# Relational graph convolution: per-relation neighbour means over normalised, rectified node features

A Trainium2 kernel in raw Bass, and a series of changes to it. Each change is traced through the code, then its result is given.

Node rows are normalised and passed through ReLU, and the edges are handled in 801 tiles, three to a group and five groups to an iteration. For each group DVE builds one-hot matrices, PE multiplies the gathered rows by them into one bank of `acc`, and DVE adds the result into an SBUF `ring` at a place read from `at_i`. Blocks of 116 nodes follow two iterations behind: `make_block` joins the sums with the nodes' own rows, PE applies the eight relation weights into `fin` and the root weight into `zp`, and DVE scales the products by inverse counts and adds them into `x_all`. ACT, DVE and PE run the same iterations, seven static ones, a loop and an `end()`, and counting semaphores order every hand-over. `check_order` raises `flag` for inputs that the fast path cannot place, and a general path then runs.

## The inputs

The reference program's inputs, by name, type and shape:

~~~text
x: float32 [6250, 128]
src: int32 [106250]
dst: int32 [106250]
edge_type_8: int32 [106250]
L0_gnn_W: float32 [8, 128, 128]
L0_gnn_W_root: float32 [128, 128]
L0_gnn_bias: float32 [128]
~~~

## The kernel

This version passes the check below. Parts that the changes do not touch are left out, as marked.

~~~python
from contextlib import ExitStack
from math import ceil, floor, sqrt
import numpy as np
import concourse.bass as bass
from concourse import mybir
P = 128
F = 128
R = 8
N = 6250
E = 106250
WHOLE = 48
SPARE = 5
RAW = P + SPARE
TILES = WHOLE + ceil((E - WHOLE * P) / RAW)
GT = 3
GROUPS = 5
IT = GT * GROUPS
BLK = 116
ITERS = ceil(TILES / IT)
BLOCKS = ceil(N / BLK)
LAG = 2
GALL = ceil(TILES / GT)
ENDG = (ITERS - 1) * GROUPS
LASTB = range(BLOCKS - LAG - 1, BLOCKS)
ENDB = LASTB[0] - 1
ENDI = ITERS - 2
EARLY = ENDI * GROUPS
LASTN = N - (BLOCKS - 1) * BLK
LC = N // P
REST = N - P * LC
REST_CUTS = (0, REST // 16 * 16, REST)
NORM_CUTS = [0, 4] + list(range(10, 47, 6)) + [LC + 1]
NORM_STEPS = len(NORM_CUTS) - 1
LOADS = 6
CH = BLOCKS // LOADS
BLK_CUTS = (0, BLK // 16 * 16, BLK)
RING = 5
LIVE = 4
SEG = BLK * R
RC = 126
RG = RC // GT
CHUNKS = ceil(TILES / RC)
ROWS_L = TILES - (CHUNKS - 1) * RC
PAD_DST = N
PAD_TYPE = 31
EPS = 1e-5
NODES_PER_TILE = N * RAW / E
FLAT = 6.0
def start_of(t):
    return t * P if t <= WHOLE else WHOLE * P + (t - WHOLE) * RAW
# ... lines 51 to 54 left out
EDGES_L = E - start_of(TILES - 1)
WINDOWS = [window(j) for j in range(GT)]
WINN = WINDOWS[-1][1]
WIN = WINN * R
OHW = max(b - a for a, b in WINDOWS) * R
SPAN = RING * BLK
TRASH = ceil(BLOCKS * SEG / P) * P
INV_STEPS = 3
ADDS = R + 1
VW = F + 4
XG = 8
AHEAD = LAG + 3
STATICS = LAG + 5
ZERO_CUTS = [0, 3200, 4800, 6400, 8000, 2 * R * (SPAN + WINN)]
ZERO_STEPS = len(ZERO_CUTS) - 1
H_STORES = 16 * (NORM_STEPS + len(REST_CUTS) - 1)
NODE_BITS = 13
NOWHERE = 1023
HOLE = float(NOWHERE << NODE_BITS)
LOOPS = 16
SLOTS = 32
ABOVE = 4096.0
LOOP_FLAG = 1024.0
PARTS = ((0, 1), (1, 2), (3, 2), (5, 2))
CHECKS = 4 * len(PARTS) + 5
RAW_TILES = ceil(E / P)
RAW_LAST = E - (RAW_TILES - 1) * P
assert WINN == 32 and BLOCKS == ITERS and GALL * GT == TILES and GALL == ENDG + 2 and CH * LOADS == BLOCKS
assert XG * GT > IT and XG <= 2 * GROUPS and N < 1 << NODE_BITS and WHOLE >= XG * GT and RC % GT == 0 and ROWS_L % GT == 0
def rgcn(nc, x, src, dst, etype, w, w_root, bias, out):
    f32, bf16, i32 = mybir.dt.float32, mybir.dt.bfloat16, mybir.dt.int32
    ALU, ACT, AX = mybir.AluOpType, mybir.ActivationFunctionType, mybir.AxisListType
    table = nc.dram_tensor("h_table", [N, F], f32, kind="Internal").ap()
    sums = nc.dram_tensor("segment_sums", [TRASH + P, VW], f32, kind="Internal").ap()
    with ExitStack() as ctx:
        def sb(name, shape, dt=f32):
            return ctx.enter_context(nc.sbuf_tensor(name, shape, dt))
        def pb(name, shape, dt=f32):
            return ctx.enter_context(nc.psum_tensor(name, shape, dt))
        def sem(name):
            return ctx.enter_context(nc.semaphore(name))
# ... lines 96 to 137 left out
        idx = sb("idx", [P, IT], i32)
        hg = sb("hg", [P, 2 * IT, F])
        onehot = sb("onehot", [P, IT, OHW])
        loophot = sb("loophot", [GT * SLOTS, GROUPS, WIN], bf16)
        ring = sb("ring", [P, 2, R, SPAN + WINN])
        blk = sb("blk", [P, R, BLK])
        own_part = sb("own_part", [P, R, BLK])
        cnt_row = sb("cnt_row", [1, R, BLK])
        cnt = sb("cnt", [BLK, R])
        unflag = sb("unflag", [BLK, R])
        cnt1 = sb("cnt1", [BLK, R])
        inv = sb("inv", [BLK, R])
        h_own = sb("h_own", [P, F])
# ... lines 151 to 192 left out
        g_row = sb("g_row", [P, 1])
        g_s = hg[:, :, :].rearrange("p s f -> p (s f)")[:, 0:R * VW].rearrange("p (r v) -> p r v", r=R)
        g_c = sb("g_c", [P, R])
        acc = pb("acc", [P, GROUPS, 2, 256])
        fin = pb("fin", [P, 2, 512])
        zp = pb("zp", [P, 512])
        cntT = zp[0:BLK, P:P + R]
        ownT = zp[:, 256:256 + BLK]
        src0_in, consts_in = sem("src0_in"), sem("consts_in")
        edges_in = [sem("src_in"), sem("dst_in"), sem("type_in")]
        x_in = [sem(f"x_in{c}") for c in range(NORM_STEPS)]
        pads, ident_made, iota_made, laps_made, low_made, rows_made = (
            sem("pads"), sem("ident_made"), sem("iota_made"), sem("laps_made"), sem("low_made"), sem("rows_made"))
# ... lines 206 to 242 left out
        block = ctx.enter_context(nc.Block())
        def static(i, value=0):
            return isinstance(i, int) and i == value
        def tiles_in(i, q):
            return GT if not isinstance(i, int) else max(0, min(GT, TILES - i * IT - q * GT))
        def block_of(i, lag):
            return i - lag if not isinstance(i, int) or 0 <= i - lag < BLOCKS else None
        def slot_at(i):
            return IT if isinstance(i, int) and i in (1, 3) else 0
        def uses_of(i):
            return (i // 2 + 1) if isinstance(i, int) and i < AHEAD - 1 else i - 1
        def from_x(i, q):
            return isinstance(i, int) and i * GROUPS + q < XG
        def part_at(i, q, step_i, step_q):
            if not isinstance(i, int) or q != step_q or not (i - step_i) % 2 or not 1 <= i - step_i <= 2 * len(PARTS) - 3:
                return None
            return (i - step_i + 1) // 2
        def terms_before(b):
            return (ADDS - 1) * b + (max(0, b - ENDB) if isinstance(b, int) else 0)
        def settled(eng):
            eng.sem_inc(passed, 1)
        def run_iterations(eng, iteration, end, before_loop=lambda: None):
            for i in range(0, STATICS):
                iteration(i)
            before_loop()
            with eng.Fori(STATICS, ENDI) as i:
                iteration(i)
            end()
        acc_flat = acc[:, :, :, :].rearrange("p q a w -> p (q a w)")
        leadT = acc_flat[0:RC, 1024:1024 + CHUNKS]
        baseT = acc_flat[:, 2048:2048 + CHUNKS * RG]
        fin_flat = fin[:, :, :].rearrange("p a w -> p (a w)")
# ... lines 275 to 282 left out
            def rows_of(v, t, rows, chunks, w, step=RAW):
                ap = [[step, rows], [1, w]] if chunks is None else [[step, rows], [RC * step, chunks], [1, w]]
                return bass.AP(v.tensor, start_of(t), ap)
# ... lines 286 to 444 left out
        def _(act):
# ... lines 446 to 456 left out
            def typed_offsets(c):
                nc.scalar.activation(e_rows[:, 2, c, 0:RAW], e_rows_i[:, 2, c, 0:RAW], ACT.Identity,
                                     bias=minus_base[:, c:c + 1], scale=float(WINN)).then_inc(type_conv, 1)
# ... lines 460 to 488 left out
            def keys_to_float(part):
                c0, n = PARTS[part]
                act.wait_ge(key_i_ready, part + 1)
                nc.scalar.activation(key_f[:, c0 * RC:(c0 + n) * RC], key_i[:, 0:n * RC], ACT.Copy).then_inc(key_ready, 1)
            words_to_sbuf(0)
            keys_to_float(0)
            def tile_h(q):
                act.wait_ge(t_norm_ready, q + 1)
                for t in range(q * GT, (q + 1) * GT):
                    nc.scalar.activation(hg[:, t, :], hg[:, t, :], ACT.Relu, bias=t_nmr[:, t:t + 1],
                                         scale=t_rstd[:, t:t + 1]).then_inc(t_h_ready, 1)
            def stage(g, q, ahead):
                act.wait_ge(group_summed, g + 1)
                settled(act)
                nc.scalar.activation(idx[:, q * GT:(q + 1) * GT], src_i[:, bass.ds((g + ahead) * GT, GT)],
                                     ACT.Copy).then_inc(idx_ready, 1)
            def own(b):
                if static(b):
                    act.wait_ge(h_blocks_in, 16 * (LOADS * (len(BLK_CUTS) - 1) + 1))
                else:
                    act.wait_ge(own_T, b)
                settled(act)
                nc.scalar.activation(h_own[0:BLK, :], h_all[0:BLK, bass.ds(b, 1), :].rearrange("p a f -> p (a f)"),
                                     ACT.Copy).then_inc(own_h, 1)
            def own_to_sbuf(b):
                act.wait_ge(own_T, b + 1)
                if not static(b):
                    act.wait_ge(z_root, b)
                    settled(act)
                    act.wait_ge(own_part_made, b)
                settled(act)
                nc.scalar.activation(hT[:, :], ownT, ACT.Copy).then_inc(own_sb, 1)
            def slot_of(b):
                return bass.ds((b % RING) * BLK, BLK)
            def take_counts(b, slot):
                act.wait_ge(summed, b + 1)
                if not static(b):
                    act.wait_ge(cnt_T, b)
                settled(act)
                nc.scalar.activation(cnt_row[:, :, :], ring[0:1, 1, :, slot], ACT.Copy).then_inc(cnt_taken, 1)
            def counts_to_sbuf(b):
                act.wait_ge(cnt_T, b + 1)
                if not static(b):
                    act.wait_ge(inv_step, INV_STEPS * b)
                settled(act)
                nc.scalar.activation(cnt[:, :], cntT, ACT.Copy).then_inc(cnt_sb, 1)
            def clear(b, slot, a):
                if a:
                    act.wait_ge(cnt_taken, b + 1)
                    settled(act)
                    act.wait_ge(own_part_made, b + 1)
                else:
                    act.wait_ge(blk_made, b + 1)
                settled(act)
                nc.scalar.activation(ring[:, a, :, slot], zeros[:, :].rearrange("p (r n) -> p r n", r=R),
                                     ACT.Copy).then_inc(slot_clear, 1)
            def iteration(i):
                b = block_of(i, LAG)
                slot = slot_of(b) if b is not None else None
                for q in range(GROUPS):
                    g = i * GROUPS + q
                    if from_x(i, q):
                        if g + 1 < XG:
                            tile_deviations(g + 1)
                        tile_h(g)
                    if static(i) and q == 1:
                        for c in range(1, CHUNKS):
                            typed_offsets(c)
                        act.wait_ge(zeros_made, 1)
                    g = g - 1
                    if not isinstance(g, int) or (AHEAD - 1) * GROUPS <= g < GALL - GROUPS:
                        stage(g, (q - 1) % GROUPS, GROUPS)
                    elif (AHEAD - 3) * GROUPS <= g < (AHEAD - 2) * GROUPS:
                        stage(g, (q - 1) % GROUPS, 2 * GROUPS)
                    if b is not None:
                        if q == 1:
                            own(b)
                        if q == 2:
                            take_counts(b, slot)
                        if q == 3:
                            own_to_sbuf(b)
                        if q == 4:
                            counts_to_sbuf(b)
                            clear(b, slot, 1)
                            clear(b, slot, 0)
                    if part_at(i, q, 1, 2) is not None:
                        words_to_sbuf(part_at(i, q, 1, 2))
                    if part_at(i, q, 1, 4) is not None:
                        keys_to_float(part_at(i, q, 1, 4))
            def end():
                b1, b2, b3 = LASTB
                stage(EARLY - 1, GROUPS - 1, GROUPS)
                own(ENDB)
                stage(EARLY, 0, GROUPS)
                take_counts(ENDB, slot_of(ENDB))
                stage(EARLY + 1, 1, GROUPS)
                own_to_sbuf(ENDB)
                counts_to_sbuf(ENDB)
                for b in LASTB:
                    own(b)
                    own_to_sbuf(b)
                    take_counts(b, slot_of(b))
                    counts_to_sbuf(b)
            def all_sources():
                act.wait_ge(src_ready, len(PARTS))
            run_iterations(act, iteration, end, all_sources)
            act.wait_ge(flag_ready, 1)
            general = act.value_load(flag[0:1, 0:1], min_val=0, max_val=1)
            with act.If(general):
                def block_h(b, n):
# ... lines 599 to 603 left out
                    act.wait_ge(g_own_T, b + 1)
                    nc.scalar.activation(hT[:, 0:n], zp[:, 0:n], ACT.Copy).then_inc(g_own_sb, 1)
                    act.wait_ge(g_T, b + 1)
                    settled(act)
                    for r in range(R):
                        at = (r % (R // 2)) * BLK
                        nc.scalar.activation(blk[:, r, 0:n], fin[:, r // (R // 2), at:at + n], ACT.Copy).then_inc(g_means_sb, 1)
                block_h(0, BLK)
                with act.Fori(1, BLOCKS - 1) as b:
# ... lines 613 to 615 left out
        def _(dve):
# ... lines 617 to 620 left out
            def clear_ring(step):
                nc.vector.memset(ring_flat[:, ZERO_CUTS[step]:ZERO_CUTS[step + 1]], 0.0).then_inc(ring_cleared, 1)
# ... lines 623 to 627 left out
            def moments(k):
                dve.wait_ge(x_in[k], 16 * (len(REST_CUTS) if k == NORM_STEPS - 1 else 1))
                for c in range(NORM_CUTS[k], NORM_CUTS[k + 1]):
                    last = nc.vector.bn_stats(stats[:, c, :], x_all[:, c, :])
# ... lines 632 to 688 left out
            def prep_done():
                dve.wait_ge(prep_step, steps[0])
# ... lines 691 to 755 left out
            def loop_keys(part):
                c0, n = PARTS[part]
                dve.wait_ge(loops_T, part + 1)
                nc.vector.tensor_scalar(loop_key[:, c0 * RG:(c0 + n) * RG], loopsT[:, 0:n * RG],
                                        -1.0, ABOVE, ALU.mult, ALU.add).then_inc(loop_key_ready, 1)
            check_steps = [0]
            def checked(instruction):
                check_steps[0] += 1
                return instruction.then_inc(check_step, 1)
            def checks_done():
                dve.wait_ge(check_step, check_steps[0])
# ... lines 767 to 805 left out
            def windows_in_ring():
                dve.wait_ge(low_made, 1)
                dve.wait_ge(base_ready, 1)
                nc.vector.tensor_tensor(dev[:, :], base[:, 0:GALL], low[:, 0:GALL], ALU.subtract).then_inc(near_step, 1)
                dve.wait_ge(near_step, 1)
                nc.vector.tensor_scalar(near[:, :], dev[:, :], 0.0, float(LIVE * BLK - WINN), ALU.max,
                                        ALU.min).then_inc(near_step, 1)
                dve.wait_ge(near_step, 2)
                nc.vector.tensor_scalar(near[:, EARLY:], near[:, EARLY:], float(BLK), None, ALU.max).then_inc(near_step, 1)
                dve.wait_ge(near_step, 3)
                nc.vector.tensor_tensor(near[:, :], near[:, :], low[:, 0:GALL], ALU.add).then_inc(near_step, 1)
                dve.wait_ge(laps_made, 1)
                dve.wait_ge(near_step, 4)
                nc.vector.tensor_scalar(laps[:, :], near[:, :], laps_at[:, 0:1], None, ALU.is_ge).then_inc(laps_ready, 1)
            def places():
                dve.wait_ge(laps_T, 1)
                nc.vector.scalar_tensor_tensor(out=at_i[:, :], in0=lapsT, scalar=-float(SPAN), in1=near[0:1, :],
                                               op0=ALU.mult, op1=ALU.add).then_inc(at_ready, 1)
                dve.wait_ge(at_ready, 1)
                dve.wait_ge(ring_cleared, ZERO_STEPS)
            by_node = iota[:, :].rearrange("p (r n) -> p r n", r=R)
            def onehots(i, q, n, between):
                g = i * GROUPS + q
                if not static(i):
                    dve.wait_ge(group_summed, g - GROUPS + 1)
                for j in range(n):
                    t = q * GT + j
                    a, e = WINDOWS[j]
                    nc.vector.tensor_scalar(onehot[:, t, 0:(e - a) * R].rearrange("p (r n) -> p r n", r=R), by_node[:, :, a:e],
                                            key_f[:, bass.ds(i * IT + t, 1)], None,
                                            ALU.is_equal).then_inc(onehot_ready, 1)
                    if between:
                        between.pop(0)()
                nc.vector.tensor_scalar(loophot[:, q, :], iota[0:GT * SLOTS, :], loop_key[:, bass.ds(g, 1)], None,
                                        ALU.is_equal).then_inc(loophot_ready, 1)
            def add_group(g, q, n, cleared_slots):
                start = dve.value_load(at_i[0:1, bass.ds(g, 1)], min_val=0, max_val=SPAN - 1)
                at = bass.ds(start, WINN)
                if cleared_slots is not None:
                    dve.wait_ge(slot_clear, cleared_slots)
                if not static(g):
                    dve.wait_ge(group_added, g)
                dve.wait_ge(group_summed, g + 1)
                nc.vector.tensor_tensor(ring[:, :, :, at], ring[:, :, :, at],
                                        acc[:, q, :, :].rearrange("p a (r n) -> p a r n", r=R),
                                        ALU.add).then_inc(group_added, 1)
            def finish_sums(b, groups):
                dve.wait_ge(group_added, groups)
                def fold():
                    k = b // RING
                    nc.vector.tensor_tensor(ring[:, :, :, 0:WINN], ring[:, :, :, 0:WINN], ring[:, :, :, SPAN:],
                                            ALU.add).then_inc(fold_done, 1)
                    dve.wait_ge(fold_done, 2 * k + 1)
                    if isinstance(b, int) and b + RING >= BLOCKS:
                        return
                    nc.vector.memset(ring[:, :, :, SPAN:], 0.0).then_inc(fold_done, 1)
                    dve.wait_ge(fold_done, 2 * k + 2)
                    settled(dve)
                if not isinstance(b, int):
                    with dve.If((b % RING) == 0):
                        fold()
                elif b % RING == 0:
                    fold()
                dve.sem_inc(summed, 1)
            def make_block(b):
                slot = bass.ds((b % RING) * BLK, BLK)
                dve.wait_ge(own_sb, b + 1)
                settled(dve)
                nc.vector.scalar_tensor_tensor(out=own_part[:, :, :], in0=ring[:, 1, :, slot], scalar=LOOP_FLAG / 2,
                                               in1=hT[:, :].unsqueeze(1).to_broadcast([P, R, BLK]),
                                               op0=ALU.is_ge, op1=ALU.mult).then_inc(own_part_made, 1)
                if not static(b):
                    dve.wait_ge(z_high, b)
                    settled(dve)
                dve.wait_ge(own_part_made, b + 1)
                settled(dve)
                nc.vector.tensor_tensor(blk[:, :, :], ring[:, 0, :, slot], own_part[:, :, :], ALU.add).then_inc(blk_made, 1)
            def inverse_counts(b):
                def without_flag():
                    dve.wait_ge(cnt_sb, b + 1)
                    nc.vector.tensor_scalar(unflag[:, :], cnt[:, :], LOOP_FLAG / 2, 1.0 - LOOP_FLAG, ALU.is_ge,
                                            ALU.mult).then_inc(inv_step, 1)
                def at_least_one():
                    dve.wait_ge(inv_step, INV_STEPS * b + 1)
                    nc.vector.scalar_tensor_tensor(out=cnt1[:, :], in0=cnt[:, :], scalar=1.0, in1=unflag[:, :],
                                                   op0=ALU.max, op1=ALU.add).then_inc(inv_step, 1)
                def inverse():
                    if not static(b):
                        dve.wait_ge(y_ready, b)
                    dve.wait_ge(inv_step, INV_STEPS * b + 2)
                    settled(dve)
                    nc.vector.reciprocal(inv[:, :], cnt1[:, :]).then_inc(inv_step, 1)
                return [without_flag, at_least_one, inverse]
            def add_terms(b, terms):
                x_b = x_all[0:BLK, bass.ds(b, 1), :].rearrange("p a f -> p (a f)")
                def term(k):
                    def step():
                        done = y_ready if k == ADDS - 1 else term_added
                        if k == 0:
                            if static(b):
                                dve.wait_ge(x_blocks_in, 16 * (LOADS * (len(BLK_CUTS) - 1) + 1))
                            dve.wait_ge(z_root, b + 1)
                            nc.vector.tensor_tensor(x_b, zp[0:BLK, 0:F], x_b, ALU.add).then_inc(done, 1)
                            return
                        r = k - 1
                        if r == 0:
                            dve.wait_ge(z_low, b + 1)
                            dve.wait_ge(inv_step, INV_STEPS * (b + 1))
                        if r == R // 2:
                            dve.wait_ge(z_high, b + 1)
                        dve.wait_ge(term_added, terms_before(b) + k)
                        at = (r % (R // 2)) * F
                        nc.vector.scalar_tensor_tensor(out=x_b, in0=fin[0:BLK, r // (R // 2), at:at + F],
                                                       scalar=inv[:, r:r + 1], in1=x_b,
                                                       op0=ALU.mult, op1=ALU.add).then_inc(done, 1)
                    return step
                return [term(k) for k in terms]
            def iteration(i):
                b, done = block_of(i, LAG), block_of(i, LAG + 1)
                for q in range(GROUPS):
                    g = i * GROUPS + q
                    between = []
                    if done is not None:
                        if q == 1:
                            between = inverse_counts(done)
                        if q >= 2:
                            between = add_terms(done, range((q - 2) * 3, (q - 1) * 3))
                    if tiles_in(i, q):
                        onehots(i, q, tiles_in(i, q), between)
                    for step in between:
                        step()
                    if isinstance(g, int) and g + 2 < XG:
                        tile_moments(g + 2)
                    if isinstance(g, int) and g + 1 < XG:
                        tile_scales(g + 1)
                    if static(i):
                        if q == 0:
                            windows_in_ring()
                        if q == 1:
                            places()
                    if not (isinstance(g, int) and (g < 2 or g - 2 >= GALL)):
                        at = (i - 1, q + 3) if q < 2 else (i, q - 2)
                        add_group(g - 2, at[1], tiles_in(*at), 2 * (done + 1) if q == 2 and done is not None else None)
                    if q == 1 and b is not None:
                        finish_sums(b, min(i * GROUPS, GALL) if isinstance(i, int) else i * GROUPS)
                    if q == 3 and b is not None:
                        make_block(b)
                    if part_at(i, q, 0, 0) is not None:
                        run_ends(part_at(i, q, 0, 0))
                    if part_at(i, q, 0, 1) is not None:
                        ranks_and_words(part_at(i, q, 0, 1))
                    if part_at(i, q, 0, 2) is not None:
                        loops_differ(part_at(i, q, 0, 2))
                    if part_at(i, q, 0, 3) is not None:
                        spare_into_hole(part_at(i, q, 0, 3), 0)
                        spare_into_hole(part_at(i, q, 0, 3), 1)
                    if part_at(i, q, 0, 4) is not None:
                        spare_into_hole(part_at(i, q, 0, 4), 2)
                        spare_into_hole(part_at(i, q, 0, 4), 3)
                    if part_at(i, q, 1, 0) is not None:
                        spare_into_hole(part_at(i, q, 1, 0), 4)
                    if part_at(i, q, 1, 1) is not None:
                        loop_tops(part_at(i, q, 1, 1))
                    if part_at(i, q, 1, 2) is not None:
                        extremes(part_at(i, q, 1, 2))
                    if part_at(i, q, 1, 3) is not None:
                        split_words(part_at(i, q, 1, 3))
                    if part_at(i, q, 1, 4) is not None:
                        loop_keys(part_at(i, q, 1, 4))
                    if static(i, 0) and q == 3:
                        loops_differ(0)
                    if static(i, 0) and q == 4:
                        extremes(0)
            def check_order():
# ... lines 980 to 1003 left out
                checked(nc.vector.tensor_tensor(row_bad[:, :, :], row_bad[:, :, :],
                                                row_ok[:, :].unsqueeze(1).to_broadcast([RC, 4, CHUNKS]), ALU.mult))
                checks_done()
                checked(nc.vector.tensor_reduce(ext[0:RC, c1:c1 + 1], row_bad[:, :, :], AX.XY, ALU.max))
                cols.append((0.5, ALU.is_gt))
                for values, op, limit in ((dev[:, :], ALU.max, LIVE * BLK - WINN + 0.5), (dev[:, :], ALU.min, -0.5),
                                          (dev[:, EARLY:], ALU.min, BLK - 0.5), (base[:, 0:1], ALU.max, 0.5)):
                    c = len(cols)
                    checked(nc.vector.tensor_reduce(ext[:, c:c + 1], values, AX.X, op))
                    cols.append((limit, ALU.is_gt if op == ALU.max else ALU.is_lt))
                assert len(cols) == CHECKS
                checks_done()
                for c, (limit, cmp) in enumerate(cols):
                    last = nc.vector.tensor_scalar(bad[:, c:c + 1], ext[:, c:c + 1], limit, None, cmp)
                checked(last)
                checks_done()
                nc.vector.tensor_reduce(bad1[:, :], bad[:, :], AX.X, ALU.max).then_inc(bad_ready, 1)
                dve.wait_ge(key_ready, len(PARTS))
                dve.wait_ge(loop_key_ready, len(PARTS))
            def in_turn(steps):
                for step in steps:
                    step()
            def add_last_terms(b):
                x_b = x_all[0:BLK, b, :]
                dve.wait_ge(z_root, b + 1)
                nc.vector.tensor_tensor(x_b, zp[0:BLK, 0:F], x_b, ALU.add).then_inc(term_added, 1)
                dve.wait_ge(z_low, b + 1)
                dve.wait_ge(inv_step, INV_STEPS * (b + 1))
                for r in range(R):
                    z = fin[0:BLK, r // (R // 2), (r % (R // 2)) * F:(r % (R // 2) + 1) * F]
                    if r == R // 2:
                        dve.wait_ge(z_high, b + 1)
                    if r == 0:
                        dve.wait_ge(y_ready, b)
                        nc.vector.tensor_scalar(even[:, :], z, inv[:, r:r + 1], None, ALU.mult).then_inc(term_added, 1)
                    else:
                        to = x_b if r % 2 else even[:, :]
                        dve.wait_ge(term_added, terms_before(b) + r)
                        nc.vector.scalar_tensor_tensor(out=to, in0=z, scalar=inv[:, r:r + 1], in1=to,
                                                       op0=ALU.mult, op1=ALU.add).then_inc(term_added, 1)
                dve.wait_ge(term_added, terms_before(b + 1))
                nc.vector.tensor_tensor(x_b, even[:, :], x_b, ALU.add).then_inc(y_ready, 1)
            def end():
                b1, b2, b3 = LASTB
                onehots(ENDI, 0, GT, [])
                add_group(EARLY - 2, 3, GT, None)
                onehots(ENDI, 1, GT, inverse_counts(ENDB - 1))
                add_group(EARLY - 1, 4, GT, None)
                finish_sums(ENDB, EARLY)
                finish_sums(b1, EARLY)
                onehots(ENDI, 2, GT, add_terms(ENDB - 1, range(0, 3)))
                add_group(EARLY, 0, GT, 2 * ENDB)
                make_block(ENDB)
                onehots(ENDI, 3, GT, add_terms(ENDB - 1, range(3, 6)))
                add_group(EARLY + 1, 1, GT, None)
                in_turn(add_terms(ENDB - 1, range(6, ADDS)))
                onehots(ENDI, 4, GT, inverse_counts(ENDB))
                for q in range(2):
                    onehots(ITERS - 1, q, GT, [])
                add_last_terms(ENDB)
                add_group(EARLY + 2, 2, GT, None)
                make_block(b1)
                add_group(EARLY + 3, 3, GT, None)
                in_turn(inverse_counts(b1))
                dve.wait_ge(bad_sum, 1)
                nc.vector.tensor_scalar(flag[:, :], badT, 1.0, None, ALU.min).then_inc(flag_ready, 1)
                add_last_terms(b1)
                add_group(EARLY + 4, 4, GT, None)
                finish_sums(b2, ENDG)
                make_block(b2)
                in_turn(inverse_counts(b2))
                add_group(ENDG, 0, GT, None)
                add_last_terms(b2)
                add_group(ENDG + 1, 1, GT, None)
                finish_sums(b3, GALL)
                make_block(b3)
                in_turn(inverse_counts(b3))
                add_last_terms(b3)
            run_iterations(dve, iteration, end, check_order)
            dve.wait_ge(flag_ready, 1)
            general = dve.value_load(flag[0:1, 0:1], min_val=0, max_val=1)
            with dve.If(general):
                def chained(ins, k):
                    ins.then_inc(g_step, 1)
# ... lines 1088 to 1092 left out
                TILE_STEPS = 6
                def edge_tile(t):
# ... lines 1095 to 1107 left out
                    key = g_seg[:, 0:1]
                    nc.vector.tensor_scalar(g_key[:, :], ones[:, :], key, None, ALU.mult).then_inc(g_keys, 1)
                    dve.wait_ge(g_spread, t + 1)
                    nc.vector.tensor_scalar(g_eq[:, :], fin[:, 0, 0:P], key, None, ALU.is_equal).then_inc(g_eq_ready, 1)
                    dve.wait_ge(g_eq_ready, t + 1)
                    chained(nc.vector.tensor_tensor(g_before[:, :], g_eq[:, :], g_low[:, :], ALU.mult), s0 + 2)
# ... lines 1114 to 1118 left out
                    nc.vector.scalar_tensor_tensor(out=g_put[:, :], in0=g_col[:, 1:2], scalar=g_col[:, 2:3],
                                                   in1=g_row[:, :], op0=ALU.mult, op1=ALU.add).then_inc(g_put_written, 1)
                    dve.wait_ge(g_put_written, t + 1)
                    dve.wait_ge(g_summed, t + 1)
                    settled(dve)
                    nc.vector.tensor_copy(g_v[:, :], fin[:, 1, 0:VW]).then_inc(g_put_ready, 1)
                edge_tile(0)
                with dve.Fori(1, RAW_TILES - 1) as t:
# ... lines 1127 to 1145 left out
        def _(pe):
# ... lines 1147 to 1177 left out
            def count_laps():
                pe.wait_ge(laps_ready, 1)
                nc.tensor.matmul(lapsT, ones[:, 0:1], laps[:, :], start=True, stop=True).then_inc(laps_T, 1)
            def sums_of(i, q, n):
                g = i * GROUPS + q
                if not static(i):
                    pe.wait_ge(group_added, g - GROUPS + 1)
                both = acc[:, q, :, :].rearrange("p a (r n) -> p a r n", r=R)
                for j in range(n):
                    t = q * GT + j
                    a, e = WINDOWS[j]
                    hot = onehot[:, t, 0:(e - a) * R]
                    pe.wait_ge(onehot_ready, i * IT + t + 1)
                    slot = slot_at(i) + t
                    if from_x(i, q):
                        pe.wait_ge(t_h_ready, i * IT + t + 1)
                    else:
                        pe.wait_ge(gathered[slot], 16 * uses_of(i))
                    nc.tensor.matmul(both[:, 0, :, a:e], hg[:, slot, :], hot.rearrange("p (r n) -> p r n", r=R),
                                     start=(j == 0), stop=(j == n - 1), skip_group_check=True)
                    halves = hot.bitcast(bf16).rearrange("p (r n h) -> p r n h", r=R, h=2)[:, :, :, 1]
                    nc.tensor.matmul(both[:, 1, :, a:e], ones_bf[:, :], halves,
                                     start=False, stop=False, skip_group_check=True)
                pe.wait_ge(loophot_ready, g + 1)
                nc.tensor.matmul(acc[:, q, 1, :], flags_bf[:, :], loophot[:, q, :],
                                 start=False, stop=True, skip_group_check=True).then_inc(group_summed, 1)
            def own_transpose(b):
                pe.wait_ge(own_h, b + 1)
                if not static(b):
                    pe.wait_ge(term_added, terms_before(b - 1) + 1)
                nc.tensor.transpose(ownT, h_own[0:BLK, :], ident[0:BLK, 0:BLK]).then_inc(own_T, 1)
            def count_transposes(b):
                pe.wait_ge(cnt_taken, b + 1)
                pe.wait_ge(own_sb, b + 1)
                settled(pe)
                for r in range(R):
                    last = nc.tensor.transpose(cntT[:, r:r + 1], cnt_row[:, r, :], ident[0:1, 0:1])
                last.then_inc(cnt_T, 1)
            def relations(b, r0, r1, done):
                if r0 == 0:
                    pe.wait_ge(blk_made, b + 1)
                if not static(b) and r0 % (R // 2) == 0:
                    if r0 == 0:
                        pe.wait_ge(term_added, terms_before(b - 1) + R // 2 + 1)
                    else:
                        pe.wait_ge(y_ready, b)
                for r in range(r0, r1):
                    at = (r % (R // 2)) * F
                    last = nc.tensor.matmul(fin[0:BLK, r // (R // 2), at:at + F], blk[:, r, :], w_sb[:, r, :],
                                            start=True, stop=True)
                if done is not None:
                    last.then_inc(done, 1)
            def root(n, first_one):
                nc.tensor.matmul(zp[0:n, 0:F], hT[:, 0:n], wr_sb[:, :], start=first_one, stop=False)
                return nc.tensor.matmul(zp[0:n, 0:F], ones[0:1, 0:n], bias_sb[:, :], start=False, stop=True)
            def root_of(b):
                pe.wait_ge(cnt_sb, b + 1)
                root(BLK, True).then_inc(z_root, 1)
            def iteration(i):
                b, done = block_of(i, LAG), block_of(i, LAG + 1)
                for q in range(GROUPS):
                    n = tiles_in(i, q)
                    if part_at(i, q, 1, 3) is not None:
                        pe.wait_ge(words_sb, part_at(i, q, 1, 3) + 1)
                    if part_at(i, q, 2, 0) is not None:
                        pe.wait_ge(loop_key_ready, part_at(i, q, 2, 0) + 1)
                    if n:
                        sums_of(i, q, n)
                    if static(i) and q == 0:
                        count_laps()
                    if static(i, 2) and q == 0:
                        pe.wait_ge(at_ready, 1)
                        pe.wait_ge(consts_in, 48)
                    if q == 0 and done is not None:
                        relations(done, R // 2 - 1, R // 2, z_low)
                        root_of(done)
                    if q == 1 and done is not None:
                        relations(done, R // 2, R, z_high)
                    if b is not None:
                        if q == 2:
                            own_transpose(b)
                        if q == 3:
                            count_transposes(b)
                        if q == 4:
                            relations(b, 0, R // 2 - 1, None)
                    if part_at(i, q, 1, 1) is not None:
                        pe.wait_ge(group_added, i * GROUPS + q - 2)
                        word_transposes(part_at(i, q, 1, 1))
                    if part_at(i, q, 1, 3) is not None:
                        pe.wait_ge(group_added, i * GROUPS + q - 2)
                        loop_transposes(part_at(i, q, 1, 3))
            def check_sum():
                pe.wait_ge(loop_key_ready, len(PARTS))
            def end():
                b1, b2, b3 = LASTB
                sums_of(ENDI, 0, GT)
                relations(ENDB - 1, R // 2 - 1, R // 2, z_low)
                root_of(ENDB - 1)
                sums_of(ENDI, 1, GT)
                relations(ENDB - 1, R // 2, R, z_high)
                own_transpose(ENDB)
                sums_of(ENDI, 2, GT)
                count_transposes(ENDB)
                sums_of(ENDI, 3, GT)
                relations(ENDB, 0, R // 2, z_low)
                root_of(ENDB)
                sums_of(ENDI, 4, GT)
                relations(ENDB, R // 2, R, z_high)
                own_transpose(b1)
                count_transposes(b1)
                relations(b1, 0, R // 2, z_low)
                root_of(b1)
                pe.wait_ge(bad_ready, 1)
                pe.wait_ge(group_added, EARLY + 3)
                nc.tensor.matmul(badT, bad1[:, :], ones[:, 0:1], start=True, stop=True).then_inc(bad_sum, 1)
                relations(b1, R // 2, R, z_high)
                own_transpose(b2)
                count_transposes(b2)
                sums_of(ITERS - 1, 0, GT)
                relations(b2, 0, R // 2, z_low)
                root_of(b2)
                relations(b2, R // 2, R, z_high)
                own_transpose(b3)
                sums_of(ITERS - 1, 1, GT)
                count_transposes(b3)
                relations(b3, 0, R // 2, z_low)
                root_of(b3)
                relations(b3, R // 2, R, z_high)
            run_iterations(pe, iteration, end, check_sum)
            pe.wait_ge(flag_ready, 1)
            general = pe.value_load(flag[0:1, 0:1], min_val=0, max_val=1)
            with pe.If(general):
                with pe.Fori(0, RAW_TILES) as t:
                    pe.wait_ge(g_keys, t + 1)
                    nc.tensor.matmul(fin[:, 0, 0:P], g_key[:, :], ident[:, :], start=True, stop=True).then_inc(g_spread, 1)
                    pe.wait_ge(g_eq_ready, t + 1)
                    pe.wait_ge(g_gathered, 16 * (t + 1))
                    nc.tensor.matmul(fin[:, 1, 0:VW], g_eq[:, :], g_h[:, :], start=True, stop=True).then_inc(g_summed, 1)
                def block_out(b, n):
                    pe.wait_ge(g_own, b + 1)
                    nc.tensor.transpose(zp[:, 0:n], h_own[0:n, :], ident[0:n, 0:n]).then_inc(g_own_T, 1)
                    pe.wait_ge(g_means, b + 1)
                    for r in range(R):
# ... lines 1321 to 1331 left out
_INS = ["x", "src", "dst", "edge_type_8", "L0_gnn_W", "L0_gnn_W_root", "L0_gnn_bias"]
def kernel(**inputs):
# ... lines 1334 to 1337 left out
    for name in _INS:
        a = np.ascontiguousarray(inputs[name])
        arrays[f"in_{name}"] = a
        args.append(nc.dram_tensor(f"in_{name}", a.shape, mybir.dt.from_np(a.dtype), kind="ExternalInput").ap())
    out = nc.dram_tensor("out_0", (N, F), mybir.dt.float32, kind="ExternalOutput").ap()
# ... lines 1343 to 1346 left out
~~~

## The check

Each version is built for the chip and then run in the instruction-level simulator with its race detector on. The run must end, and the outputs must be finite and agree with the reference within bounds. A version can fail by a data race (a PSUM bank conflict among them), a semaphore race, a deadlock, NaN or inf, wrong values, a read of memory that it has not written, or a refusal by the build. The simulator fills memory that was never written with NaN and refuses most reads of bytes that still belong to an earlier tile.

## Change 1, to the kernel above

~~~diff
--- before.py
+++ after.py
@@ -141,7 +141,6 @@
         loophot = sb("loophot", [GT * SLOTS, GROUPS, WIN], bf16)
         ring = sb("ring", [P, 2, R, SPAN + WINN])
         blk = sb("blk", [P, R, BLK])
-        own_part = sb("own_part", [P, R, BLK])
         cnt_row = sb("cnt_row", [1, R, BLK])
         cnt = sb("cnt", [BLK, R])
         unflag = sb("unflag", [BLK, R])
@@ -196,6 +195,7 @@
         acc = pb("acc", [P, GROUPS, 2, 256])
         fin = pb("fin", [P, 2, 512])
         zp = pb("zp", [P, 512])
+        own_part = fin[:, 0, 0:R // 2 * BLK].rearrange("p (r n) -> p r n", r=R // 2)
         cntT = zp[0:BLK, P:P + R]
         ownT = zp[:, 256:256 + BLK]
         src0_in, consts_in = sem("src0_in"), sem("consts_in")
@@ -511,11 +511,10 @@
                 nc.scalar.activation(h_own[0:BLK, :], h_all[0:BLK, bass.ds(b, 1), :].rearrange("p a f -> p (a f)"),
                                      ACT.Copy).then_inc(own_h, 1)
             def own_to_sbuf(b):
-                act.wait_ge(own_T, b + 1)
                 if not static(b):
                     act.wait_ge(z_root, b)
                     settled(act)
-                    act.wait_ge(own_part_made, b)
+                act.wait_ge(own_part_made, 2 * b + 2)
                 settled(act)
                 nc.scalar.activation(hT[:, :], ownT, ACT.Copy).then_inc(own_sb, 1)
             def slot_of(b):
@@ -536,9 +535,9 @@
                 if a:
                     act.wait_ge(cnt_taken, b + 1)
                     settled(act)
-                    act.wait_ge(own_part_made, b + 1)
+                    act.wait_ge(own_part_made, 2 * b + 2)
                 else:
-                    act.wait_ge(blk_made, b + 1)
+                    act.wait_ge(blk_made, 2 * b + 2)
                 settled(act)
                 nc.scalar.activation(ring[:, a, :, slot], zeros[:, :].rearrange("p (r n) -> p r n", r=R),
                                      ACT.Copy).then_inc(slot_clear, 1)
@@ -869,17 +868,20 @@
                 dve.sem_inc(summed, 1)
             def make_block(b):
                 slot = bass.ds((b % RING) * BLK, BLK)
-                dve.wait_ge(own_sb, b + 1)
-                settled(dve)
-                nc.vector.scalar_tensor_tensor(out=own_part[:, :, :], in0=ring[:, 1, :, slot], scalar=LOOP_FLAG / 2,
-                                               in1=hT[:, :].unsqueeze(1).to_broadcast([P, R, BLK]),
-                                               op0=ALU.is_ge, op1=ALU.mult).then_inc(own_part_made, 1)
-                if not static(b):
-                    dve.wait_ge(z_high, b)
-                    settled(dve)
-                dve.wait_ge(own_part_made, b + 1)
-                settled(dve)
-                nc.vector.tensor_tensor(blk[:, :, :], ring[:, 0, :, slot], own_part[:, :, :], ALU.add).then_inc(blk_made, 1)
+                dve.wait_ge(own_T, b + 1)
+                for half, z_done in ((0, z_low), (1, z_high)):
+                    rs = slice(half * (R // 2), (half + 1) * (R // 2))
+                    if half == 0 and not static(b):
+                        dve.wait_ge(term_added, terms_before(b - 1) + R // 2 + 1)
+                    if half == 1:
+                        dve.wait_ge(blk_made, 2 * b + 1)
+                    nc.vector.scalar_tensor_tensor(out=own_part, in0=ring[:, 1, rs, slot], scalar=LOOP_FLAG / 2,
+                                                   in1=ownT.unsqueeze(1).to_broadcast([P, R // 2, BLK]),
+                                                   op0=ALU.is_ge, op1=ALU.mult).then_inc(own_part_made, 1)
+                    if not static(b):
+                        dve.wait_ge(z_done, b)
+                    dve.wait_ge(own_part_made, 2 * b + half + 1)
+                    nc.vector.tensor_tensor(blk[:, rs, :], ring[:, 0, rs, slot], own_part, ALU.add).then_inc(blk_made, 1)
             def inverse_counts(b):
                 def without_flag():
                     dve.wait_ge(cnt_sb, b + 1)
@@ -1053,8 +1055,8 @@
                 finish_sums(b1, EARLY)
                 onehots(ENDI, 2, GT, add_terms(ENDB - 1, range(0, 3)))
                 add_group(EARLY, 0, GT, 2 * ENDB)
+                onehots(ENDI, 3, GT, add_terms(ENDB - 1, range(3, 6)))
                 make_block(ENDB)
-                onehots(ENDI, 3, GT, add_terms(ENDB - 1, range(3, 6)))
                 add_group(EARLY + 1, 1, GT, None)
                 in_turn(add_terms(ENDB - 1, range(6, ADDS)))
                 onehots(ENDI, 4, GT, inverse_counts(ENDB))
@@ -1215,12 +1217,9 @@
                 last.then_inc(cnt_T, 1)
             def relations(b, r0, r1, done):
                 if r0 == 0:
-                    pe.wait_ge(blk_made, b + 1)
-                if not static(b) and r0 % (R // 2) == 0:
-                    if r0 == 0:
-                        pe.wait_ge(term_added, terms_before(b - 1) + R // 2 + 1)
-                    else:
-                        pe.wait_ge(y_ready, b)
+                    pe.wait_ge(blk_made, 2 * b + 2)
+                if not static(b) and r0 == R // 2:
+                    pe.wait_ge(y_ready, b)
                 for r in range(r0, r1):
                     at = (r % (R // 2)) * F
                     last = nc.tensor.matmul(fin[0:BLK, r // (R // 2), at:at + F], blk[:, r, :], w_sb[:, r, :],
~~~

The change replaces the SBUF buffer `own_part` with a half-size view of `fin` bank 0, has `make_block` work in two halves reading `ownT` directly, and renumbers the waits. Two things are to be checked: whether `fin` bank 0 and the `zp` bank are touched by one engine at a time around `make_block`, and whether every wait on `own_part_made` and `blk_made` matches two increments per block.

`own_part` takes columns 0 to 463 of the first of `fin`'s two banks, where PE puts relations 0 to 3. Block 0 finds no products there; before half 0 of a later block writes it, DVE waits for `terms_before(b - 1) + R // 2 + 1`: the root term and r = 0 to 3 of block `b - 1`, of which r = 0 waited for `z_low`. PE returns to the bank in `relations(b, 0, ...)`, behind `blk_made` at `2 * b + 2`. In `end()` terms 3 to 5 now precede `make_block(ENDB)`, so its 8 * 49 + 5 = 397 is reached. In `zp`, `own_T` releases DVE's two reads, `own_part_made` at `2 * b + 2` then releases ACT's copy, and `own_sb` releases `count_transposes`. Each bank has one user at a time.

Each half increments both semaphores once, so block b ends at 2b + 2. The adds wait for 2b + 1 and 2b + 2, and half 1 waits for `blk_made` at 2b + 1 before overwriting `own_part`. `clear` and `relations` wait for 2b + 2, which covers both halves. `z_low` and `z_high` at b protect the halves of `blk`.

Verdict: it passes the check.

Result: the version passed the check.

## Change 2, on top of change 1

~~~diff
--- before.py
+++ after.py
@@ -511,10 +511,9 @@
                 nc.scalar.activation(h_own[0:BLK, :], h_all[0:BLK, bass.ds(b, 1), :].rearrange("p a f -> p (a f)"),
                                      ACT.Copy).then_inc(own_h, 1)
             def own_to_sbuf(b):
+                act.wait_ge(own_T, b + 1)
                 if not static(b):
                     act.wait_ge(z_root, b)
-                    settled(act)
-                act.wait_ge(own_part_made, 2 * b + 2)
                 settled(act)
                 nc.scalar.activation(hT[:, :], ownT, ACT.Copy).then_inc(own_sb, 1)
             def slot_of(b):
@@ -1055,8 +1054,8 @@
                 finish_sums(b1, EARLY)
                 onehots(ENDI, 2, GT, add_terms(ENDB - 1, range(0, 3)))
                 add_group(EARLY, 0, GT, 2 * ENDB)
+                make_block(ENDB)
                 onehots(ENDI, 3, GT, add_terms(ENDB - 1, range(3, 6)))
-                make_block(ENDB)
                 add_group(EARLY + 1, 1, GT, None)
                 in_turn(add_terms(ENDB - 1, range(6, ADDS)))
                 onehots(ENDI, 4, GT, inverse_counts(ENDB))
~~~

The change makes `own_to_sbuf` wait on `own_T` instead of `own_part_made`, and puts `make_block(ENDB)` in `end()` before the `onehots` call carrying terms 3 to 5. Two things are to be checked: whether ACT's read of `ownT` and PE's write of `cntT` stay apart from `make_block`'s reads of `ownT`, and whether the `term_added` count awaited by `make_block(ENDB)` is reached by instructions issued before it.

`own_transpose(b)` increments `own_T` once, and two readers of `ownT` now wait for that same value, `b + 1`: `make_block(b)` on DVE and `own_to_sbuf(b)` on ACT. ACT's other wait, `z_root` at b, concerns block `b - 1`, and for block 0 `static(b)` skips it. So in iteration 2, once `own_T` is 1, DVE's reads and ACT's copy of `zp[:, 256:256 + BLK]` are both free to run. They cover 128 partitions of one bank. The Trainium skill's PSUM page counts two engines reading one bank and quadrant together as a collision that returns wrong data. `count_transposes` waits only for `cnt_taken` and `own_sb`, so PE's write of `cntT` in that bank is not ordered behind DVE's reads either.

`make_block(ENDB)` holds a second fault. It awaits 8 * 49 + 5 = 397 on `term_added`, while terms 0 to 2 of block 49 bring it to 395 and terms 3 and 4 stand behind it on DVE. That stop belongs to block 50; the unordered reads of `zp` already occur at block 0.

Verdict: it fails with a data race.

Result: the version failed with a data race.

~~~text
PsumBankConflict: PSUM bank conflict (core 0): Activation READ(zp) and the earlier DVE READ(zp) both use PSUM bank 7, partitions 0-31, and nothing orders them: the earlier instruction is DVE instruction #336 and engine Activation is only synchronized with DVE instructions through #325. Two engines may not access one 2048-byte PSUM bank within the same 32-partition quadrant at the same time, reads included and whether or not their bytes overlap (here partitions 0-127 on DVE and 0-127 on Activation): the bank is one single-ported RAM per partition and the hardware does not arbitrate. On trn2 the NEFF runs to completion and NRT reports TRAINIUM_NC_ERROR_TYPE_PSUM_COLLISION (NRT_EXEC_COMPLETED_WITH_ERR, code 1004), a colliding read can return corrupted data and a colliding Activation or DVE write is mostly dropped; measured for every pairing of a PE write, an Activation read or write and a DVE read or write in one block, clean across quadrants and across banks. Order the two with a semaphore wait, or put them on different banks. (neuron-cc's scheduler fences such pairs, in a pass concourse does not run; Tile serializes the accesses to each PSUM bank.)
[cut]
~~~

## Change 3, on top of change 1

~~~diff
--- before.py
+++ after.py
@@ -1055,8 +1055,8 @@
                 finish_sums(b1, EARLY)
                 onehots(ENDI, 2, GT, add_terms(ENDB - 1, range(0, 3)))
                 add_group(EARLY, 0, GT, 2 * ENDB)
+                make_block(ENDB)
                 onehots(ENDI, 3, GT, add_terms(ENDB - 1, range(3, 6)))
-                make_block(ENDB)
                 add_group(EARLY + 1, 1, GT, None)
                 in_turn(add_terms(ENDB - 1, range(6, ADDS)))
                 onehots(ENDI, 4, GT, inverse_counts(ENDB))
@@ -1211,6 +1211,7 @@
             def count_transposes(b):
                 pe.wait_ge(cnt_taken, b + 1)
                 pe.wait_ge(own_sb, b + 1)
+                pe.wait_ge(own_part_made, 2 * b + 2)
                 settled(pe)
                 for r in range(R):
                     last = nc.tensor.transpose(cntT[:, r:r + 1], cnt_row[:, r, :], ident[0:1, 0:1])
~~~

The change puts `make_block(ENDB)` in `end()` before the `onehots` call carrying terms 3 to 5, and adds a wait on `own_part_made` to `count_transposes`. Two things are to be checked: whether `count_transposes(b)` waits only for DVE work that does not itself depend on it, and whether the `term_added` count that `make_block(ENDB)` awaits is reached by terms issued before it.

`count_transposes(b)` already waits for `own_sb` at b + 1 in the line above, and `own_to_sbuf(b)` makes that increment only behind its own wait for `own_part_made` at `2 * b + 2`. The added wait is therefore already satisfied when PE comes to it. What `make_block(b)` needs from PE is `own_T` at b + 1 and `z_low` and `z_high` at b, all issued earlier on PE's queue. No circle forms at this place.

`make_block(ENDB)` is block 50, and its half 0 waits for `term_added` at 8 * 49 + 5 = 397. Blocks 0 to 48 give 392, and terms 0 to 2 of block 49, carried by `onehots(ENDI, 2, ...)`, make 395. Terms 3 and 4, which would give 396 and 397, are carried by `onehots(ENDI, 3, ...)`, now behind the wait on the same in-order DVE queue. DVE waits for itself. `own_part_made` stays at 100 while ACT's `own_to_sbuf(50)` needs 102; `own_sb` stays at 50 while PE needs 51; `flag_ready` never comes. The kernel cannot end.

Verdict: it deadlocks.

Result: the version deadlocked.

~~~text
DeadlockException: Deadlock detected!
simulate(): machine quiescent with 6 timeline(s) still parked — deadlock:
  Core 0: DVE waits for an instruction of its own.
  The program has branches, so an instruction said to be still to come may never run.
  Core 0: DVE is stuck at I-3202 (TensorScalarPtr, kernel.py:878): term_added (Sem218) is 395 and must be >= 397. DVE I-3214 (TensorScalarPtr, kernel.py:920) would add 1, but comes 7 instructions after this wait, on the same engine; 40 more instructions would add to it.
  Core 0: PL is stuck at I-618 (TensorLoad, kernel.py:424): flag_ready (Sem224) is 0 and must be >= 1. DVE I-3343 (TensorScalarPtr, kernel.py:1071) would add 1, but comes 74 instructions after I-3202, where DVE is stuck.
[cut]
~~~
